# A change to a kernel

A Trainium2 kernel in raw Bass. Each change is traced through the code before it is run; then its result is given, and at the end why.

## The inputs

From the reference program:

~~~python
kernel_name = 'mk_gnn_resnorm_d4_gnn_r8_89de73'
~~~

The reference program's inputs, by name, type and shape:

~~~text
x: float32 [12500, 64]
src: int32 [200000]
dst: int32 [200000]
edge_type_33: int32 [200000]
edge_weight1: float32 [200000, 1]
L0_gnn_relation_emb: float32 [32, 64]
L1_gnn_msg_W: float32 [2, 64, 129]
L1_gnn_msg_b: float32 [2, 64]
L1_gnn_gru_Wih: float32 [2, 192, 64]
L1_gnn_gru_bih: float32 [2, 192]
L1_gnn_gru_Whh: float32 [2, 192, 64]
L1_gnn_gru_bhh: float32 [2, 192]
L2_gnn_W1_l: float32 [64, 16]
L2_gnn_b1: float32 [16]
L2_gnn_W1_r: float32 [64, 16]
L2_gnn_W2_l: float32 [16, 64]
L2_gnn_b2: float32 [64]
L2_gnn_W2_r: float32 [16, 64]
L3_gnn_W1_l: float32 [128, 64]
L3_gnn_b1: float32 [128]
L3_gnn_W1_r: float32 [128, 64]
L3_gnn_W2_l: float32 [64, 128]
L3_gnn_b2: float32 [64]
L3_gnn_W2_r: float32 [64, 128]
~~~

## The kernel

This version passes the check below. Parts that the changes do not touch are left out, as marked.

~~~python
import concourse.bass as bass
from concourse import mybir
from contextlib import ExitStack
FP32 = mybir.dt.float32
BF16 = mybir.dt.bfloat16
I32 = mybir.dt.int32
I16 = mybir.dt.int16
ALU = mybir.AluOpType
ACT = mybir.ActivationFunctionType
AX = mybir.AxisListType
P = 128
D = 64
N = 12500
NB = -(-N // P)
LAST = N - (NB - 1) * P
E = 200000
EP, EC = 125, E // 125
R = 32
G = 32
QG = G // 4
HG = G // 2
ANSWERS = 6
MIXES = 3
UNROLL = 5
GROUPS = 52
TILES = GROUPS * G
assert TILES >= E // P + NB and GROUPS % 2 == 0
ITERS = GROUPS // 2
assert (ITERS - 1) % UNROLL == 0
W = D + 2
TW = 104
C_EE, C_NE, C_IN, C_A, C_PP, C_OM, C_IO, C_KC = range(96, TW)
RW = D + 3
CH = 5
HC = 40
NCH = HC // CH
GITERS = EC // HC // 2
HI, LO = 13, 8
PARTS = 5
PC = EC // PARTS
assert PC % CH == 0 and HI * LO >= NB
KB = 7
NITERS = NB // KB
assert NITERS * KB == NB and NITERS % 2 == 0
LC = 2 * KB
LNC = NB // LC
MIN_NORM = 1e-15
MAX_NORM = 1.0 - 0.004
ARTANH_MAX = 1.0 - 1e-7
RICCI = 1e-7
LN_EPS = 1e-5
PASSES = 8
AHEAD = (2, 2)
SLOTS = 56
def build(nc, a, out):
    ctx = ExitStack()
    with ctx:
        def sb(name, shape, dt=FP32):
# ... lines 59 to 65 stand in the diff
        head_hots = nc.dram_tensor("head_hots", (2 * GROUPS, P, HG * P), FP32, kind="Internal").ap()
        table_hyp = nc.dram_tensor("table_hyp", (NB * P, TW), FP32, kind="Internal").ap()
        table_lin = nc.dram_tensor("table_lin", (NB * P, D), FP32, kind="Internal").ap()
        x_room = sb("xs", [P, NB, D])
        xs = x_room[:, 0:NB, :]
        acc = sb("acc", [P, NB + 2, D])
        tab = sb("tab", [P, NB, TW])
        rows = sb("rows", [P, 2, G, TW])
        onehot = sb("onehot", [P, 2, G, P])
        head0 = sb("head0", [P, G, TW])
        rel0 = sb("rel0", [P, G, RW])
        msg = sb("msg", [P, G, D])
        type_hot = sb("type_hot", [P, 2, G, R])
        sel_t = sb("sel_t", [P, 2, 4 * P])
        pay = sb("pay", [P, 2, G, 4], I32)
        sc = sb("sc", [P, SLOTS, G])
        blocks = sb("blocks", [1, TILES], I16)
        firsts = sb("firsts", [1, 2 * GROUPS], I16)
        degree = sb("degree", [P, NB, 2])
        stat = sb("stat", [P, 6, NB])
        iota = sb("iota", [P, P])
        ident = sb("ident", [P, P])
        before = sb("before", [P, P], BF16)
        notbefore = sb("notbefore", [P, P], BF16)
        ones_bf = sb("ones_bf", [P, P], BF16)
        zeros_bf = sb("zeros_bf", [P, P], BF16)
        relT = sb("relT", [D, R])
        relblk = sb("relblk", [P, 4, RW])
        flat_x = x_room[:, :, :].rearrange("p b d -> p (b d)")
        head = [head0[:, :, :], flat_x[:, 0:G * TW].rearrange("p (t c) -> p t c", c=TW)]
        rel = [rel0[:, :, :], flat_x[:, G * TW:G * (TW + RW)].rearrange("p (t c) -> p t c", c=RW)]
        type_t = flat_x[:, 0:QG * P].rearrange("p (q e) -> p q e", e=P)
        flat_rel = rel0[:, :, :].rearrange("p t c -> p (t c)")
        w_c1 = flat_rel[:, 0:2 * P].rearrange("p (l c) -> p l c", l=2)
        w_c2 = flat_rel[:, 2 * P:4 * P].rearrange("p (l c) -> p l c", l=2)
        w_u = flat_rel[:, 7 * P:10 * P].rearrange("p (t c) -> p t c", t=2)
        w_x = flat_rel[0:D + 3, 10 * P:14 * P].rearrange("p (t c) -> p t c", t=2)
        b_c1 = flat_rel[:, 4 * P:4 * P + 2]
        b_c2 = flat_rel[:, 5 * P:6 * P].rearrange("p (l c) -> p l c", l=2)
        flat_head = head0[:, :, :].rearrange("p t c -> p (t c)")
        w_msg = flat_head[0:D, 14 * D:18 * D].rearrange("p (t c) -> p t c", t=2)
        w_cnt_room = flat_head[0:D + 1, 18 * D:18 * D + 2 * (D + 3)]
        w_cnt = w_cnt_room.rearrange("p (t c) -> p t c", t=2)
        w_ih = flat_head[0:D + 1, 2 * D:8 * D].rearrange("p (t d) -> p t d", t=2)
        w_hh = flat_head[0:D + 1, 8 * D:14 * D].rearrange("p (t d) -> p t d", t=2)
        flat_rows = rows[:, :, :, :].rearrange("p a b c -> p (a b c)")
        big = flat_rows[:, 0:NB * D].rearrange("p (b d) -> p b d", d=D)
        y = tab[:, :, :].rearrange("p a b -> p (a b)")[:, 0:NB * D].rearrange("p (b d) -> p b d", d=D)
        flat_hot = onehot[:, :, :, :].rearrange("p a b c -> p (a b c)")
        hist = flat_hot.bitcast(BF16)[0:EP, 0:2 * HC * NB].rearrange("p (h c b) -> p h c b", h=2, b=NB)
        flat_tab = tab[:, :, :].rearrange("p a b -> p (a b)")
        edges_in = acc[:, :, :].rearrange("p a b -> p (a b)").bitcast(I32)[0:EP, 0:4 * EC].rearrange("p (k c) -> p k c", k=4)
        later = flat_hot.bitcast(BF16)[0:EP, 2 * HC * NB:4 * HC * NB].rearrange("p (h c b) -> p h c b", h=2, b=NB)
        stage = flat_rows.bitcast(I32)[:, 0:2 * HC * 4].rearrange("p (h c k) -> p h c k", h=2, k=4)
        keyf = [flat_rows.bitcast(BF16)[0:EP, 800 + EC * k:800 + EC * k + EC] for k in range(2)]
        addr = flat_rows.bitcast(I32)[:, 2100:2100 + 2 * HC].rearrange("p (h c) -> p h c", h=2)
        posf = flat_rows[0:EP, 2200:2200 + HC]
        posi = flat_rows.bitcast(I32)[0:EP, 2250:2250 + 4 * HC].rearrange("p (k c) -> p k c", k=4)
        picked = flat_rows[0:EP, 2500:2500 + CH * NB].rearrange("p (c b) -> p c b", b=NB)
        start_f = flat_rows[:, 3000:3000 + CH * NB].rearrange("p (c b) -> p c b", b=NB)
        count_f = flat_rows[:, 3500:3500 + CH * NB].rearrange("p (c b) -> p c b", b=NB)
        bucket = flat_rows[:, 4000:4000 + 6 * NB].rearrange("p (k b) -> p k b", b=NB)
        bucket_i = flat_rows.bitcast(I32)[:, 4600:4600 + 2 * NB].rearrange("p (k b) -> p k b", b=NB)
        TPP = TILES // P
        tile_no = flat_rows[:, 4800:4800 + TPP]
        tile_blk = flat_rows[:, 4820:4820 + TPP]
        tile_off = [flat_rows.bitcast(I16)[:, 2 * (4840 + 20 * k):2 * (4840 + 20 * k) + TPP] for k in range(2)]
        tile_first = [flat_rows.bitcast(I16)[:, 2 * (4848 + 20 * k):2 * (4848 + 20 * k) + TPP] for k in range(2)]
        tile_cmp = flat_rows[:, 4900:4900 + TPP * NB].rearrange("p (t b) -> p t b", b=NB)
        flat_msg = msg[:, :, :].rearrange("p a b -> p (a b)")
        fill = flat_msg.bitcast(I32)[:, 0:G * 4].rearrange("p (t k) -> p t k", k=4)
        rel_sq = flat_msg[:, 512:512 + 4 * D].rearrange("p (a b) -> p a b", b=D)
        early = head0[:, :, :].rearrange("p t c -> p (t c)")
        key_early = early.bitcast(I32)[0:EP, 0:EC]
        type_early = early.bitcast(BF16)[0:EP, 2 * EC:3 * EC]
        key_hot = early.bitcast(BF16)[0:EP, 0:HC * P].rearrange("p (c n) -> p c n", n=P)
# ... lines 142 to 160 left out
        sq_early = flat_hot[:, 4000:4000 + HB * D].rearrange("p (b d) -> p b d", d=D)
        q_in = flat_hot[:, 4000:4000 + KB * P].rearrange("p (b c) -> p b c", c=P)
        q_turned = flat_hot[:, 5000:5000 + KB * P].rearrange("p (b c) -> p b c", c=P)
        pair = [ctx.enter_context(nc.psum_tensor(f"pair{i}", [P, 1024], FP32)) for i in range(4)]
        bank = [pair[i // 2][:, 512 * (i % 2):512 * (i % 2) + 512] for i in range(8)]
        ps_sel, ps_head = (bank[0], bank[2]), bank[3]
        ps_types, ps_rel = bank[0], (bank[3], bank[0])
        ps_iota = bank[1][:, 0:P]
        ps_mix = bank[1][:, P:2 * P].rearrange("p (k t) -> p k t", k=4)
        ps_weight = bank[0][:, 0:NB]
        ps_half = [p[:, :] for p in pair[2:4]]
        ps_sort_iota = bank[2][:, 3 * P:4 * P]
        ps_degree = [bank[7][:, P * k:P * k + NB] for k in range(2)]
        ps_total = [bank[0], bank[3]]
        ps_digits = bank[4][0:CH * HI, 0:CH * LO]
        ps_q = [(bank[4], bank[5], bank[6]), (bank[0], bank[1], bank[2])]
        tick = {k: sem(f"tick_{k}") for k in ("sp", "pool", "dve", "act", "pe")}
        arrived = sem("arrived")
        loads = sem("loads")
        consts_here = sem("consts_here")
        src_here = sem("src_here")
        fill_here = sem("fill_here")
        edges_here = sem("edges_here")
        filled = sem("filled")
        rows_here = sem("rows_here")
        classes_ready = sem("classes_ready")
        stores = sem("stores")
        cleared = sem("cleared")
        x_again = sem("x_again")
        S = {}
        for k in range(2):
            for n in ("hist_counted", "count_hot", "start_ready", "ranked", "rank_read", "staged", "hot_ready", "key_hot", "degree_read"):
                S[n, k] = sem(f"{n}_{k}")
            S["sent", k] = [sem(f"sent_{k}_{h}") for h in range(2)]
            for n in ("norms_asked", "norms_done", "q_staged", "q_transposed", "q_copied", "q_made", "q_kept"):
                S[n, k] = sem(f"{n}_{k}")
        loaded = [sem(f"loaded_{h}") for h in range(2)]
        rel_moved = [sem(f"rel_moved_{h}") for h in range(2)]
        hot_moved = [[sem(f"hot_moved_{h}_{u}") for u in range(2)] for h in range(2)]
        transposed, sel_copied = sem("transposed"), sem("sel_copied")
        TURNS = GROUPS * QG
        types_made, types_turned, types_kept, rel_made, rel_kept = (
            sem(x) for x in ("types_made", "types_turned", "types_kept", "rel_made", "rel_kept"))
        hot_made, rows_free, accumulated, scattered = (sem(x) for x in ("hot_made", "rows_free", "accumulated", "scattered"))
        LOADED, HOT, FREE, ADDED, SUMMED = ITERS * 16, GROUPS * 2, GROUPS + 2, GROUPS * 2 + 2, GROUPS * 2
        for n in range(PASSES):
            if n < 2:
                S["gathered", n] = [sem(f"gathered_{n}_{h}") for h in range(2)]
                for m in ("fetched", "fetch_copied", "asked", "answered", "coefficients", "mixed"):
                    S[m, n] = sem(f"{m}_{n}")
        for n in range(3):
            for m in ("blk_staged", "blk_transposed", "blk_copied", "blk_made", "blk_act", "blk_act2", "blk_back"):
                S[m, n + 10] = sem(f"{m}_{n}")
        halves_gathered = [[[sem(f"half_gathered_{n}_{h}_{u}") for u in range(2)] for h in range(2)] for n in range(2)]
        blk_mid, blk_mid_kept, weights_made, weights_kept = (sem(x) for x in ("blk_mid", "blk_mid_kept", "weights_made", "weights_kept"))
        normed, centred, squared = (sem(x) for x in ("normed", "centred", "squared"))
        block = ctx.enter_context(nc.Block())
        EPB = 5
        def over(v, w):
            return v.unsqueeze(2).to_broadcast([v.shape[0], v.shape[1], w])
        def meet(eng, k):
            eng.drain().then_inc(arrived, 1)
            eng.wait_ge(arrived, EPB * k)
        def await_reg(eng, who, s, v):
            eng.wait_ge(s, v)
            eng.sem_inc(tick[who], 1)
        HALF_HERE = HG * 16
        def rows_half(m, h, u):
            return halves_gathered[(m - 2) // 3][h][u], (m - 2) % 3 * ITERS * HALF_HERE
        def half(u):
# ... lines 231 to 237 stand in the diff
                     "pass4", "c0a", "pass5", "c0b", "pass6", "c1a", "pass7", "c1b"):
            BN[name] = b_next
            b_next += 1
        slot = iter(range(SLOTS))
        def run(n):
            q = [next(slot) for _ in range(n)][0]
            return sc[:, q:q + n, :]
        Q4, T1, T2, BB, BA, CC, CN, YU, NR, RD = (run(n) for n in (4, 2, 2, 2, 2, 4, 2, 2, 2, 2))
        PA, PB, MS, EW, EO, SQ, RS, LN = (run(n) for n in (2, 2, 2, 4, 4, 2, 2, 2))
        S1, YM, DN = BB, T1, T2
        US, KD, XY, DD, DP, DC, U1, U2, U3, N2, A1, B1 = (run(1)[:, 0, :] for _ in range(12))
        @block.sync
        def _(sp):
            sp.dma_start(edges_in[:, 0, :], a["src"]).then_inc(src_here, 16)
            sp.dma_start(fill, a["no_edge"]).then_inc(fill_here, 16)
            for t, name in ((iota, "iota"), (ident, "ident")):
                sp.dma_start(t[:, :], a[name]).then_inc(consts_here, 16)
            for k, name in ((1, "dst"), (2, "edge_type_33")):
                sp.dma_start(edges_in[:, k, :], a[name]).then_inc(edges_here, 16)
            sp.dma_start(edges_in[:, 3, :].bitcast(FP32), a["edge_weight1"]).then_inc(edges_here, 16)
            sp.wait_ge(fill_here, 16)
            with sp.Fori(0, GROUPS) as g:
                for k in range(2):
                    sp.dma_start(pv[k][bass.ds(g, 1)].rearrange("a q t k -> (a q) t k"), fill).then_inc(filled, 16)
            sp.wait_ge(cleared, 1)
            sp.dma_start(relT[:, :], a["relT"]).then_inc(loads, 16)
            for j in range(4):
                sp.dma_start(relblk[R * j:R * j + R, j, 0:D], a["L0_gnn_relation_emb"]).then_inc(loads, 16)
            sp.dma_start(tab[:, 0:NB - 1, 0:D], a["x"][0:(NB - 1) * P, :].rearrange("(b p) d -> p b d", p=P)).then_inc(loads, 16)
            sp.dma_start(tab[0:LAST, NB - 1, 0:D], a["x"][(NB - 1) * P:N, :]).then_inc(loads, 16)
            stored = 0
            for k in range(2):
                sp.wait_ge(S["start_ready", k], 1)
                sp.dma_start(block_rows[k].rearrange("k (p t) -> (k p) t", p=P), tile_off[k]).then_inc(stores, 16)
                sp.dma_start(first_rows[k].rearrange("k (p t) -> (k p) t", p=P), tile_first[k]).then_inc(stores, 16)
                stored += 32
            sp.wait_ge(stores, stored)
            def load_rowoff(k):
                sp.dma_start(blocks[0:1, :], block_rows[k]).then_inc(rows_here, 16)
                sp.dma_start(firsts[0:1, :], first_rows[k].rearrange("k (n t) -> k n t", t=HG)[:, :, 0],
                             allow_slow_non_contiguous=True).then_inc(rows_here, 16)
                sp.wait_ge(rows_here, 32 * (k + 1))
            def load_pay(k, i, h):
                sp.dma_start(pay[:, h, :, :],
                             pv[k][bass.ds(2 * i + h, 1)].rearrange("a q t k -> (a q) t k")).then_inc(loaded[h], 16)
            def load_rel(i, h):
                sp.dma_start(rel[h].rearrange("p t c -> p (t c)"),
                             rel_rows[bass.ds(2 * i + h, 1)].rearrange("a q c -> (a q) c")).then_inc(rel_moved[h], 16)
            def store_rel(i, h):
                await_reg(sp, "sp", rel_kept, 2 * QG * i + (QG * h + QG))
                sp.dma_start(rel_rows[bass.ds(2 * i + h, 1)].rearrange("a q c -> (a q) c"),
                             rel[h].rearrange("p t c -> p (t c)")).then_inc(rel_moved[h], 16)
            def store_hot(i, h, u):
                await_reg(sp, "sp", types_made, 6 * i + (3 * h + u + 2))
                sp.dma_start(head_hots[bass.ds(4 * i + (2 * h + u), 1)].rearrange("a q c -> (a q) c"), hot_half[u]).then_inc(hot_moved[h][u], 16)
            def load_hot(m, i, h, u, free):
                if free:
                    await_reg(sp, "sp", scattered, 4 * i + (m * SUMMED + 2 * h + u - 3))
                sp.dma_start(onehot[:, h, half(u), :].rearrange("p t n -> p (t n)"),
                             head_hots[bass.ds(4 * i + (2 * h + u), 1)].rearrange("a q c -> (a q) c")).then_inc(hot_moved[h][u], 16)
            def types_pair(i, free):
                for h in range(2):
                    if free:
                        await_reg(sp, "sp", types_made, 6 * i + 3 * (h - 1))
                    load_pay(0, i, h)
                for h in range(2):
                    for u in range(2):
                        store_hot(i, h, u)
                for h in range(2):
                    store_rel(i, h)
# ... lines 308 to 310 left out
            def run_pass(m, k):
# ... lines 312 to 316 left out
                with sp.Fori(1, ITERS) as i:
                    for h in range(2):
                        if m < 2:
                            await_reg(sp, "sp", S["gathered", m][h], i * (G * 16))
# ... lines 321 to 334 left out
            def store_table(dst, srcv):
                nonlocal stored
                sp.dma_start(dst.rearrange("(b p) c -> p b c", p=P), srcv).then_inc(stores, 16)
                stored += 16
                sp.wait_ge(stores, stored)
            def store_steps(dst, srcv, s, before_):
                nonlocal stored
                v = dst.rearrange("(b p) c -> p b c", p=P)
# ... lines 343 to 356 left out
            for h in range(2):
                sp.wait_ge(S["sent", 0][h], GITERS * HC * 16)
# ... lines 359 to 365 left out
            for h in range(2):
                sp.wait_ge(rel_moved[h], LOADED)
                for u in range(2):
                    sp.wait_ge(hot_moved[h][u], LOADED)
            meet(sp, BN["prep0"])
            first_lists(0)
            run_pass(0, 0)
            first_lists(0)
            store_steps(table_hyp, tab, S["q_kept", 1], 0)
            meet(sp, BN["hop0"])
            run_pass(1, 0)
            first_lists(0)
            sp.wait_ge(cleared, 2)
            sp.dma_start(xs[:, 0:NB - 1, :], a["x"][0:(NB - 1) * P, :].rearrange("(b p) d -> p b d", p=P)).then_inc(x_again, 16)
            sp.dma_start(xs[0:LAST, NB - 1, :], a["x"][(NB - 1) * P:N, :]).then_inc(x_again, 16)
            for t in range(2):
                sp.dma_start(w_cnt[0:D, t, D + 1:D + 2], a["msg_b"][t]).then_inc(x_again, 16)
                sp.dma_start(w_cnt[0:D, t, D + 2:D + 3], a["msg_We"][t]).then_inc(x_again, 16)
                sp.dma_start(w_msg[:, t, :], a["msg_Wx"][t]).then_inc(x_again, 16)
                sp.dma_start(w_ih[0:D, t, :], a["WihT"][t]).then_inc(x_again, 16)
                sp.dma_start(w_ih[D:D + 1, t, :], a["L1_gnn_gru_bih"][t:t + 1, :]).then_inc(x_again, 16)
                sp.dma_start(w_hh[0:D, t, :], a["WhhT"][t]).then_inc(x_again, 16)
                sp.dma_start(w_hh[D:D + 1, t, :], a["L1_gnn_gru_bhh"][t:t + 1, :]).then_inc(x_again, 16)
            for l, (h, names) in enumerate(((16, ("L2_gnn_W1_l", "L2_gnn_W1_r", "L2_gnn_W2_l", "L2_gnn_W2_r", "L2_b1c")),
                                            (128, ("L3_W1_lT", "L3_W1_rT", "L3_W2_lT", "L3_W2_rT", "L3_b1c")))):
                sp.dma_start(w_c1[0:D, l, 0:h], a[names[0]]).then_inc(x_again, 16)
                sp.dma_start(w_c1[D:P, l, 0:h], a[names[1]]).then_inc(x_again, 16)
                sp.dma_start(w_c2[0:h, l, 0:D], a[names[2]]).then_inc(x_again, 16)
                sp.dma_start(w_c2[0:h, l, D:P], a[names[3]]).then_inc(x_again, 16)
                sp.dma_start(b_c1[0:h, l:l + 1], a[names[4]]).then_inc(x_again, 16)
            sp.dma_start(b_c2[:, 0, :], a["L2_gnn_b2"].partition_broadcast(P)).then_inc(x_again, 16)
            sp.dma_start(b_c2[:, 1, :], a["L3_gnn_b2"].partition_broadcast(P)).then_inc(x_again, 16)
            store_normed(0)
            meet(sp, BN["hop1"])
            run_pass(2, 0)
            first_lists(0)
            store_steps(table_lin, y, S["blk_back", 10], 1)
            meet(sp, BN["gru0"])
            run_pass(3, 0)
            first_lists(1)
            load_rowoff(1)
            store_normed(1)
            meet(sp, BN["gru1"])
            for l in range(2):
                run_pass(4 + 2 * l, 1)
                first_lists(1)
                store_steps(table_lin, big, S["blk_back", 12], l * NITERS)
                meet(sp, BN[f"c{l}a"])
                run_pass(5 + 2 * l, 1)
                if l == 0:
                    first_lists(1)
                    store_normed(2)
                    meet(sp, BN["c0b"])
                else:
                    for c in range(LNC):
                        sp.wait_ge(normed, 3 * LNC + (c + 1))
                        whole = LC * c + LC if c + 1 < LNC else NB - 1
                        sp.dma_start(out[LC * c * P:whole * P, :].rearrange("(b p) d -> p b d", p=P), xs[:, LC * c:whole, :]).then_inc(stores, 16)
                    sp.dma_start(out[(NB - 1) * P:N, :], xs[0:LAST, NB - 1, :]).then_inc(stores, 16)
                    stored += 16 * LNC + 16
                    sp.wait_ge(stores, stored)
                    meet(sp, BN["c1b"])
        @block.gpsimd
        def _(pool):
            pool.wait_ge(filled, 2 * GROUPS * 16)
            for k in range(2):
                sent = S["sent", k]
                with pool.Fori(0, GITERS) as i:
                    for h in range(2):
                        await_reg(pool, "pool", S["staged", k], 2 * i + (h + 1))
# ... lines 436 to 443 stand in the diff
            meet(pool, BN["prep0"])
            def gather(m, i, h):
                await_reg(pool, "pool", loaded[h], 16 * i + ((m + 1) * LOADED + 16))
                await_reg(pool, "pool", rows_free, 2 * i + (m * FREE + h + 1))
                for t in range(G):
                    pool.indirect_dma_start(
                        out=rows[:, h, t, :], out_offset=None, in_=table_hyp[:, :],
                        in_offset=bass.IndirectOffsetOnAxis(ap=pay[:, h, t, 0:1], axis=0)).then_inc(S["gathered", m][h], 16)
            def gather_half(m, i, h, u):
                if u == 0:
                    await_reg(pool, "pool", loaded[h], 16 * i + ((m + 1) * LOADED + 16))
                await_reg(pool, "pool", scattered, 4 * i + (m * SUMMED + 2 * h + u - 3))
                for t in range(HG * u, HG * u + HG):
                    pool.indirect_dma_start(
                        out=rows[:, h, t, 0:D], out_offset=None, in_=table_lin[:, :],
                        in_offset=bass.IndirectOffsetOnAxis(ap=pay[:, h, t, 0:1], axis=0)).then_inc(rows_half(m, h, u)[0], 16)
            def mix(m, g, h):
                for u in range(2):
                    rl = rel[h][:, half(u), 0:D]
                    if u == 0:
                        await_reg(pool, "pool", S["coefficients", m], MIXES * g + 1)
                    nc.gpsimd.tensor_tensor(rl, rl, over(EO[:, 3, half(u)], D), ALU.mult).then_inc(S["mixed", m], 1)
            def run_pass(m):
                if m < 2:
                    gather(m, 0, 0)
                    gather(m, 0, 1)
                    with pool.Fori(0, ITERS - 1) as i:
                        for h in range(2):
                            mix(m, 2 * i + h, h)
                            gather(m, i + 1, h)
                    mix(m, GROUPS - 2, 0)
                    mix(m, GROUPS - 1, 1)
                else:
                    with pool.Fori(0, ITERS) as i:
                        for h in range(2):
                            for u in range(2):
                                gather_half(m, i, h, u)
                for h in range(2):
                    if m < 2:
                        pool.wait_ge(S["gathered", m][h], ITERS * G * 16)
                    else:
                        for u in range(2):
                            here, past = rows_half(m, h, u)
                            pool.wait_ge(here, ITERS * HALF_HERE + past)
                meet(pool, BN[f"pass{m}"])
            run_pass(0)
            meet(pool, BN["hop0"])
            run_pass(1)
            meet(pool, BN["hop1"])
            run_pass(2)
            meet(pool, BN["gru0"])
            run_pass(3)
            meet(pool, BN["gru1"])
            for l in range(2):
                run_pass(4 + 2 * l)
                meet(pool, BN[f"c{l}a"])
                run_pass(5 + 2 * l)
                meet(pool, BN[f"c{l}b"])
        @block.tensor
        def _(pe):
            def count(k, hot_, h, first):
                for c in range(NCH):
                    last = nc.tensor.matmul(ps_total[k][:, 0:CH * NB], ones_bf[0:EP, :],
                                            hot_[:, h, c * CH:c * CH + CH, :].rearrange("p c b -> p (c b)"),
                                            start=first and c == 0, stop=False, skip_group_check=True)
                last.then_inc(S["hist_counted", k], 1)
            place = bank[1]
            def place_from_start(k):
                pe.wait_ge(S["start_ready", k], 1)
                nc.tensor.matmul(place[0:EP, 0:CH * NB], ident[:, 0:EP], start_f.rearrange("p c b -> p (c b)"),
# ... lines 514 to 523 left out
            def degrees(k, i, h, first):
                await_reg(pe, "pe", S["key_hot", k], 2 * i + (h + 1))
                for c in range(HC):
# ... lines 527 to 645 left out
            def fetch_group(m, i, h):
# ... lines 647 to 649 left out
                for q in range(QG):
                    pe.load(regs, blocks[0:1, bass.ds(g * G + 4 * q, 4)])
# ... lines 652 to 654 left out
            def load_sums(g, u, blocks_, first):
                pe.load(blocks_, blocks[0:1, bass.ds(g * G + HG * u, HG)])
# ... lines 657 to 815 left out
        def _(act):
# ... lines 817 to 851 left out
            def run_pass(m):
# ... lines 853 to 874 left out
                def group(g, h, ahead):
# ... lines 876 to 883 left out
                    nc.scalar.activation(LN[:, 0, :], A1, ACT.Ln, bias=iota[:, 1:2], scale=1.0)
                    nc.scalar.activation(LN[:, 1, :], A1, ACT.Ln, bias=iota[:, 1:2], scale=-1.0).then_inc(S["answered", m], 1)
# ... lines 886 to 969 left out
                s, done = 12, l * NITERS
                def turned(step, h):
                    await_reg(act, "act", S["blk_transposed", s], step + (done + 1))
                    copy_turned(s, h, False)
                def hidden(step, h, after):
                    await_reg(act, "act", blk_mid, step + (done + 1))
                    if after:
                        await_reg(act, "act", S["blk_made", s], step + (done - 1))
                    for b, w in ((0, 4), (4, KB - 4)):
                        last = nc.scalar.activation(st_hTs[h][:, b:b + w, :], bank[2 + b // 4][:, 0:w * P].rearrange("p (b c) -> p b c", c=P),
                                                    ACT.Relu, bias=b_c1[:, l:l + 1])
                    last.then_inc(blk_mid_kept, 1)
                turned(0, 0)
                turned(1, 1)
                hidden(0, 0, False)
                turned(2, 0)
                hidden(1, 1, False)
                with act.Fori(0, NITERS // 2 - 2) as i:
                    for h in range(2):
                        turned(2 * i + (h + 3), 1 - h)
                        hidden(2 * i + (h + 2), h, True)
                turned(NITERS - 1, 1)
                for step in (NITERS - 2, NITERS - 1):
                    hidden(step, step % 2, True)
            run_pass(2)
            gru(0)
            meet(act, BN["gru0"])
            run_pass(3)
            gru(1)
            meet(act, BN["gru1"])
            for l in range(2):
                run_pass(4 + 2 * l)
                conv(l)
                meet(act, BN[f"c{l}a"])
                run_pass(5 + 2 * l)
                square(4 + l, y)
                act.wait_ge(S["blk_act2", 12], l + 1)
                nc.scalar.activation(stat[:, 1, :], stat[:, 0, :], ACT.Sqrt).then_inc(S["blk_act", 12], 1)
                meet(act, BN[f"c{l}b"])
        @block.vector
        def _(dve):
            V = nc.vector
            def tt(o, x, y_, op, last=True):
                r = V.tensor_tensor(o, x, y_, op)
                if last:
                    dve.drain()
                return r
            def ts(o, x, c1, op1, c2=None, op2=None):
                if op2 is None:
                    V.tensor_scalar(o, x, c1, None, op1)
                else:
                    V.tensor_scalar(o, x, c1, c2, op1, op2)
                dve.drain()
            def stt(o, x, c, y_, o1, o2):
                V.scalar_tensor_tensor(out=o, in0=x, scalar=c, in1=y_, op0=o1, op1=o2)
                dve.drain()
            def recip(o, x):
                V.reciprocal(o, x)
                dve.drain()
            def rsum(o, x):
                V.reduce_sum(o, x, axis=AX.X)
                dve.drain()
            V.memset(relblk[:], 0.0)
            V.memset(tab[64:128, NB - 1, 0:D], 0.0)
            V.memset(ones_bf[:, :], 1.0)
            V.memset(zeros_bf[:, :], 0.0)
            V.memset(stage, 0)
            dve.drain().then_inc(cleared, 1)
            dve.wait_ge(consts_here, 32)
            V.tensor_copy(ps_sort_iota, iota[:, :])
            tt(start_f.rearrange("p c b -> p (c b)")[:, 0:P], ident[:, :], iota[:, :], ALU.mult)
# ... lines 1041 to 1047 stand in the diff
            V.tensor_scalar(tile_no, iota[:, 0:TPP], bucket[:, 0, 0:1], None, ALU.add)
            dve.drain()
            V.tensor_copy(stat[:, 5, 0:TPP], tile_no)
            def make_hist(k, hot_, h, c0):
                V.tensor_tensor(hot_[:, h, :, :], over(keyf[k][:, bass.ds(c0, HC)], NB),
                                ps_sort_iota[0:EP, 0:NB].unsqueeze(1).to_broadcast([EP, HC, NB]), ALU.is_equal)
            def make_key(k):
                V.tensor_scalar(key_early, edges_in[:, k, :], 7, None, ALU.arith_shift_right)
                dve.drain()
                V.tensor_copy(keyf[k], key_early)
                dve.drain()
            def starts(k):
                if k == 0:
                    dve.wait_ge(S["hist_counted", 0], PARTS)
                    V.tensor_tensor(by_class.rearrange("p (c v w) -> p c v w", c=CH, v=HI),
                                    ps_digits.rearrange("p (c w) -> p c w", c=CH).unsqueeze(2).to_broadcast([CH * HI, CH, HI, LO]),
                                    ident[0:CH * HI, 0:CH * HI].rearrange("p (c v) -> p c v", c=CH).unsqueeze(3).to_broadcast([CH * HI, CH, HI, LO]),
                                    ALU.mult)
                    dve.drain().then_inc(classes_ready, 1)
                dve.wait_ge(S["hist_counted", k], 2 * GITERS if k else PARTS + 1)
                V.tensor_copy(count_f.rearrange("p c b -> p (c b)"), ps_total[k][:, 0:CH * NB])
                dve.drain()
                rsum(bucket[:, 1, :], count_f.rearrange("p c b -> p b c"))
                ts(bucket[:, 2, :], bucket[:, 1, :], float(P - 1), ALU.add)
                V.tensor_copy(bucket_i[:, 0, :], bucket[:, 2, :])
                dve.drain()
                V.tensor_scalar(bucket_i[:, 1, :], bucket_i[:, 0, :], 7, None, ALU.arith_shift_right)
                dve.drain()
                V.tensor_scalar(bucket[:, 2, :], bucket_i[:, 1, :], 1, None, ALU.max)
                V.memset(bucket[:, 3, :], 1.0)
                dve.drain()
                V.tensor_tensor_scan(bucket[:, 4, :], bucket[:, 3, :], bucket[:, 2, :], 0.0, ALU.mult, ALU.add)
                dve.drain()
                tt(bucket[:, 5, :], bucket[:, 4, :], bucket[:, 2, :], ALU.subtract)
                ts(start_f[:, 0, :], bucket[:, 5, :], float(P), ALU.mult)
                for c in range(1, CH):
                    tt(start_f[:, c, :], start_f[:, c - 1, :], count_f[:, c - 1, :], ALU.add)
                tt(tile_cmp, over(stat[:, 5, 0:TPP], NB), bucket[:, 4, :].unsqueeze(1).to_broadcast([P, TPP, NB]), ALU.is_ge)
                rsum(tile_blk, tile_cmp)
                ts(tile_blk, tile_blk, float(NB - 1), ALU.min)
                V.tensor_copy(tile_off[k], tile_blk)
                V.tensor_scalar(tile_first[k], tile_blk, float(NB - HG), None, ALU.min)
                dve.drain().then_inc(S["start_ready", k], 1)
            def rank(k, i, h):
                c0 = i * (2 * HC) + h * HC
                make_hist(k, hist, h, c0)
                dve.drain().then_inc(S["hot_ready", k], 1)
                await_reg(dve, "dve", S["sent", k][h], i * (HC * 16))
                V.tensor_copy(stage[0:EP, h, :, 0], edges_in[:, 1 - k, bass.ds(c0, HC)])
                V.tensor_scalar(stage[0:EP, h, :, 1], edges_in[:, k, bass.ds(c0, HC)], P - 1, None, ALU.bitwise_and)
                V.tensor_copy(stage[0:EP, h, :, 2], edges_in[:, 2, bass.ds(c0, HC)])
                V.tensor_copy(stage[0:EP, h, :, 3].bitcast(FP32), edges_in[:, 3, bass.ds(c0, HC)].bitcast(FP32))
                dve.drain()
                for c in range(NCH):
                    await_reg(dve, "dve", S["ranked", k], (2 * i + h) * NCH + (c + 1))
                    V.tensor_tensor(picked, bank[1][0:EP, 0:CH * NB].rearrange("p (c b) -> p c b", b=NB),
                                    hist[:, h, c * CH:c * CH + CH, :], ALU.mult).then_inc(S["rank_read", k], 1)
                    dve.drain()
                    rsum(posf[:, c * CH:c * CH + CH], picked)
                V.tensor_copy(posi[:, 0, :], posf)
                dve.drain()
                V.tensor_scalar(posi[:, 1, :], posi[:, 0, :], P - 1, 5, ALU.bitwise_and, ALU.logical_shift_left)
                V.tensor_scalar(posi[:, 2, :], posi[:, 0, :], 7, G - 1, ALU.arith_shift_right, ALU.bitwise_and)
                V.tensor_scalar(posi[:, 3, :], posi[:, 0, :], -(P * G), None, ALU.bitwise_and)
                dve.drain()
                V.tensor_tensor(posi[:, 1, :], posi[:, 1, :], posi[:, 2, :], ALU.bitwise_or)
                dve.drain()
                V.tensor_tensor(addr[0:EP, h, :], posi[:, 1, :], posi[:, 3, :], ALU.bitwise_or)
                dve.drain().then_inc(S["staged", k], 1)
                await_reg(dve, "dve", S["degree_read", k], 2 * i + h)
                V.tensor_tensor(key_hot, over(stage[0:EP, h, :, 1], P),
                                ps_sort_iota[0:EP, :].unsqueeze(1).to_broadcast([EP, HC, P]), ALU.is_equal)
# ... lines 1120 to 1144 left out
            stt(type_early, none_early, float(R), type_early, ALU.mult, ALU.add)
# ... lines 1146 to 1148 left out
            for h in range(2):
                rank(0, 0, h)
                make_hist(1, later, h, h * HC)
                dve.drain().then_inc(S["count_hot", 1], 1)
            with dve.Fori(1, GITERS) as i:
                for h in range(2):
                    rank(0, i, h)
                    await_reg(dve, "dve", S["hist_counted", 1], 2 * i + (h - 1))
                    make_hist(1, later, h, i * (2 * HC) + h * HC)
                    dve.drain().then_inc(S["count_hot", 1], 1)
            starts(1)
            def squares_early(v, o):
                for b in range(0, NB, HB):
                    tt(sq_early, v[:, b:b + HB, :], v[:, b:b + HB, :], ALU.mult)
# ... lines 1163 to 1168 left out
            def prepare(k):
# ... lines 1170 to 1178 left out
                tt(stat[:, 4, :], stat[:, 2, :], stat[:, 3, :], ALU.mult)
# ... lines 1180 to 1182 left out
                tt(stat[:, 2, :], stat[:, 4, :], stat[:, 4, :], ALU.mult)
                tt(stat[:, 2, :], stat[:, 2, :], stat[:, 0, :], ALU.mult)
                V.tensor_copy(tab[:, :, C_PP], stat[:, 2, :])
                ts(stat[:, 3, :], stat[:, 2, :], -1.0, ALU.mult, 1.0, ALU.add)
# ... lines 1187 to 1201 left out
            def types(i, h, turned=True):
# ... lines 1203 to 1205 left out
                V.tensor_tensor(type_hot[:, h, :, :], over(pay[:, h, :, 2], R),
                                ps_sort_iota[:, 1:R + 1].unsqueeze(1).to_broadcast([P, G, R]), ALU.is_equal)
# ... lines 1208 to 1215 left out
            for h in range(2):
                dve.wait_ge(S["sent", 0][h], GITERS * HC * 16)
                rank(1, 0, h)
            dve.wait_ge(loads, 7 * 16)
            tt(rel_sq, relblk[:, :, 0:D], relblk[:, :, 0:D], ALU.mult)
# ... lines 1221 to 1249 left out
            def both(v):
                return v.unsqueeze(1).to_broadcast([P, 2, G])
            def four(v):
                return v.unsqueeze(1).to_broadcast([P, 4, G])
            def messages(m, g, h, aside):
# ... lines 1255 to 1260 left out
                MUL, ADD, SUB, MAX, MIN = ALU.mult, ALU.add, ALU.subtract, ALU.max, ALU.min
# ... lines 1262 to 1406 left out
            def make_hot(m, i, h):
                await_reg(dve, "dve", loaded[h], 16 * i + ((m + 1) * LOADED + 16))
                V.tensor_tensor(onehot[:, h, :, :], over(pay[:, h, :, 1], P),
                                ps_iota.unsqueeze(1).to_broadcast([P, G, P]), ALU.is_equal)
# ... lines 1411 to 1415 left out
            def add_half(m, g, u):
                dve.load(reg, firsts[0:1, bass.ds(2 * g + u, 1)])
                at = bass.ds(dve.snap(reg, min_val=0, max_val=NB - HG) * D, HG * D)
                V.tensor_tensor(flat_acc[:, at], flat_acc[:, at], ps_half[u], ALU.add)
# ... lines 1420 to 1427 left out
            def hyp_group(m, i, h, aside):
                await_reg(dve, "dve", S["gathered", m][h], (i + 1) * (G * 16))
# ... lines 1430 to 1432 left out
            def run_pass(m):
                if m < 2:
                    dve.sem_inc(rows_free, 2)
                V.tensor_copy(ps_iota, iota[:, :])
# ... lines 1437 to 1442 left out
                if m < 2:
# ... lines 1444 to 1451 left out
                    def add_only(g):
                        def add(u):
                            sum_made(m, g, u)
                            add_half(m, g, u)
                        return (dve.drain, lambda: add(0), dve.drain, lambda: add(1))
# ... lines 1457 to 1466 left out
                else:
                    if m in (5, 7):
                        tt(y, y, b_c2[:, m // 2 - 2, :].unsqueeze(1).to_broadcast([P, NB, D]), ALU.add)
                        tt(y, y, xs, ALU.add)
# ... lines 1471 to 1480 left out
            def hop(k, n0):
# ... lines 1482 to 1487 left out
                tt(stat[:, 1, :], stat[:, 1, :], stat[:, 2, :], ALU.mult)
                ts(stat[:, 1, :], stat[:, 1, :], 1e-12, ALU.max)
                recip(stat[:, 3, :], stat[:, 1, :])
                tt(stat[:, 2, :], stat[:, 2, :], stat[:, 3, :], ALU.mult)
                tt(tab[:, :, 0:D] if k == 0 else acc[:, 0:NB, :], acc[:, 0:NB, :], over(stat[:, 2, :], D), ALU.mult)
            def layernorm(n, v, ask_s, done_s, done_n):
                rsum(stat[:, 2, :], v)
                ts(stat[:, 2, :], stat[:, 2, :], 1.0 / D, ALU.mult)
# ... lines 1496 to 1499 left out
                ts(stat[:, 0, :], stat[:, 0, :], 1.0 / D, ALU.mult, LN_EPS, ALU.add)
# ... lines 1501 to 1503 left out
                for c in range(LNC):
                    V.tensor_tensor(xs[:, chunk(c), :], v[:, chunk(c), :], over(stat[:, 1, chunk(c)], D), ALU.mult)
# ... lines 1506 to 1510 left out
            tt(stat[:, 3, :], stat[:, 2, :], stat[:, 2, :], ALU.mult)
            tt(stat[:, 0, :], stat[:, 0, :], stat[:, 3, :], ALU.mult)
# ... lines 1513 to 1524 left out
            stt(acc[:, 0:NB, :], tab[:, :, 0:D], 0.5, acc[:, 0:NB, :], ALU.mult, ALU.add)
            stt(acc[:, 0:NB, :], xs, 1.25, acc[:, 0:NB, :], ALU.mult, ALU.add)
            layernorm(0, acc[:, 0:NB, :], S["norms_asked", 1], S["norms_done", 1], 4)
            meet(dve, BN["hop1"])
            def gru(t):
# ... lines 1530 to 1535 left out
                def stage_blocks(step, h, after):
# ... lines 1537 to 1542 left out
                    V.tensor_tensor(st_n[:, :, D:P], xin[:, bl, :], degree[:, bl, 0:1].to_broadcast([P, KB, D]), ALU.mult)
                    dve.drain().then_inc(S["blk_staged", s], 1)
                def finish(step):
# ... lines 1546 to 1548 left out
                    tt(hn, hn, r, ALU.mult)
                    V.tensor_tensor(n, n, hn, ALU.add)
                    dve.drain().then_inc(S["blk_act2", s], 1)
                    V.tensor_tensor(r, xin[:, bl, :], z, ALU.mult)
                    ts(z, z, -1.0, ALU.mult, 1.0, ALU.add)
                    await_reg(dve, "dve", S["blk_act", s], 2 * step + 2)
                    tt(st_o, st_o, z, ALU.mult)
                    V.tensor_tensor(y[:, bl, :], st_o, r, ALU.add)
# ... lines 1557 to 1565 left out
                if t == 1:
                    tt(y, y, xs, ALU.add)
                    layernorm(1, y, S["blk_act2", s], S["blk_act", s], 2 * NITERS + 1)
            def conv_a(l):
# ... lines 1570 to 1572 left out
                def stage_blocks(step, h, after):
# ... lines 1574 to 1576 left out
                    V.tensor_tensor(st_us[h][:, :, 0:D], acc[:, bl, :], stat[:, 4:5, bl].rearrange("p a b -> p b a").to_broadcast([P, KB, D]), ALU.mult)
# ... lines 1578 to 1594 left out
            def conv_b(l):
                s = 12
                tt(acc[:, 0:NB, :], acc[:, 0:NB, :], over(stat[:, 4, :], D), ALU.mult)
                tt(y, y, acc[:, 0:NB, :], ALU.add)
# ... lines 1599 to 1613 left out
def kernel(**inputs):
# ... lines 1615 to 1619 left out
    for k in ("src", "dst", "edge_type_33", "edge_weight1"):
# ... lines 1621 to 1632 left out
    x["iota"] = _np.tile(_np.arange(P, dtype=_np.float32), (P, 1))
    x["ident"] = _np.eye(P, dtype=_np.float32)
    x["no_edge"] = _np.stack([_np.arange(P * G).reshape(P, G), _np.full((P, G), -1), _np.ones((P, G)), _np.zeros((P, G))], 2).astype(_np.int32)
    nc = _bacc.Bacc("TRN2", target_bir_lowering=False, num_devices=1)
    arrays, aps = {}, {}
    for name, v in x.items():
        v = _np.ascontiguousarray(v)
        arrays[f"in_{name}"] = v
        aps[name] = nc.dram_tensor(f"in_{name}", v.shape, _mybir.dt.from_np(v.dtype), kind="ExternalInput").ap()
    out = nc.dram_tensor("out_0", (N, D), _mybir.dt.float32, kind="ExternalOutput").ap()
# ... lines 1643 to 1645 left out
~~~

## The check

Each version is built for the chip and then run in the instruction-level simulator with its race detector on. The run must end, and the outputs must be finite and agree with the reference within bounds. A version can fail by a data race, a semaphore race, a deadlock, NaN or inf, wrong values, a read of memory that it has not written, or a refusal by the build. The simulator fills memory that was never written with NaN and refuses most reads of bytes that still belong to an earlier tile.

## Change 1, to the kernel above

~~~diff
--- before.py
+++ after.py
@@ -59,7 +59,7 @@
             return ctx.enter_context(nc.sbuf_tensor(name, shape, dt))
         def sem(name):
             return ctx.enter_context(nc.semaphore(name))
-        payload = [nc.dram_tensor(f"payload_{k}", (TILES * P, 4), I32, kind="Internal").ap() for k in ("src", "dst")]
+        payload = [nc.dram_tensor(f"payload_{k}", ((TILES + 2 * HC) * P, 4), I32, kind="Internal").ap() for k in ("src", "dst")]
         first_rows = [nc.dram_tensor(f"first_rows_{k}", (1, TILES), I16, kind="Internal").ap() for k in ("src", "dst")]
         block_rows = [nc.dram_tensor(f"block_rows_{k}", (1, TILES), I16, kind="Internal").ap() for k in ("src", "dst")]
         rel_rows = nc.dram_tensor("rel_rows", (GROUPS, P, G * RW), FP32, kind="Internal").ap()
@@ -231,7 +231,7 @@
             return slice(HG * u, HG * u + HG)
         def chunk(c):
             return slice(LC * c, LC * c + LC)
-        pv = [p.rearrange("(g q t) k -> g q t k", q=P, t=G) for p in payload]
+        pv = [p[0:TILES * P, :].rearrange("(g q t) k -> g q t k", q=P, t=G) for p in payload]
         b_next = 1
         BN = {}
         for name in ("prep0", "pass0", "hop0", "pass1", "hop1", "pass2", "gru0", "pass3", "gru1",
@@ -436,8 +436,7 @@
                         for c in range(HC):
                             pool.indirect_dma_start(
                                 out=payload[k][:, :], out_offset=bass.IndirectOffsetOnAxis(ap=addr[:, h, c:c + 1], axis=0),
-                                in_=stage[:, h, c, :], in_offset=None,
-                                bounds_check=TILES * P - 1, oob_is_err=False).then_inc(sent[h], 16)
+                                in_=stage[:, h, c, :], in_offset=None).then_inc(sent[h], 16)
             for k in range(2):
                 for h in range(2):
                     pool.wait_ge(S["sent", k][h], GITERS * HC * 16)
@@ -1041,7 +1040,7 @@
             rsum(stat[:, 0, 0:1], start_f.rearrange("p c b -> p (c b)")[:, 0:P])
             V.tensor_scalar(before[:, :], iota[:, :], stat[:, 0, 0:1], None, ALU.is_gt)
             V.tensor_scalar(notbefore[:, :], iota[:, :], stat[:, 0, 0:1], None, ALU.is_le)
-            V.tensor_scalar(start_f.rearrange("p c b -> p (c b)")[:, 0:2 * HC], iota[:, 0:2 * HC], 0.0, float(TILES * P), ALU.mult, ALU.add)
+            V.tensor_scalar(start_f.rearrange("p c b -> p (c b)")[:, 0:2 * HC], iota[:, 0:2 * HC], float(P), float(TILES * P), ALU.mult, ALU.add)
             V.tensor_scalar(bucket[:, 0, 0:1], stat[:, 0, 0:1], float(TPP), None, ALU.mult)
             dve.drain()
             V.tensor_scalar(addr.rearrange("p h c -> p (h c)"), start_f.rearrange("p c b -> p (c b)")[:, 0:2 * HC], stat[:, 0, 0:1], None, ALU.add)
~~~

### Trace

1. The diff, in order.
 - `payload`: rows grow from TILES * P to (TILES + 2 * HC) * P, for both k.
 - `pv`: views only `p[0:TILES * P, :]`, with the same (g q t) k shape.
 - Scatter: `bounds_check=TILES * P - 1, oob_is_err=False` is dropped; `then_inc(sent[h], 16)` stays.
 - `start_f` seed for `addr`: multiplier 0.0 becomes float(P), so the columns differ.

2. Sizes. N = 12500 gives NB = 98. GROUPS = 52 and G = 32 give TILES = 1664, so TILES * P = 212992. HC = 40, so 2 * HC = 80 and payload has 1744 * 128 = 223232 rows. The growth is 10240 rows of 16 bytes, 160 KiB of DRAM per payload. SBUF does not change.

3. What does `addr` hold? The seed is iota[:, 0:80] * 128 + 212992, so column j holds 212992 + 128j. iota is np.tile(arange(P)), hence column j is j. Then `addr` adds stat[:, 0, 0:1], which is the row sum of ident * iota, the partition number p. So addr[p, j] = 212992 + 128j + p. The maximum is 212992 + 128*79 + 127 = 223231, the last row. All values are below 2^24, so fp32 is exact.

4. Which rows of addr stay at the seed? `rank` writes `addr[0:EP, h, :]` with EP = 125, so partitions 125, 126 and 127 keep the seed. The scatter uses `addr[:, h, c:c + 1]`, all 128 partitions, so three padding rows go out per DMA. Before, their addresses were 212992 + p, past the bound, and were skipped. Now they land in the tail, at row 212992 + 128(40h + c) + p, inside the tensor.

5. Does a destination repeat within one DMA? Partitions 125..127 differ by p, so no. Edge rows 0..124 get positions below 212992: posi is start plus rank, with at most E // P + NB = 1562 + 98 = 1660 tiles, fewer than 1664. No overlap with the tail.

6. Do different DMAs write the same tail rows? Different (h, c) give different 128-row bands, so the 80 DMAs of one trip are disjoint. The same (h, c) recurs on the next trip i + 1: EC = 1600, GITERS = 1600 // 40 // 2 = 20. Is the recurrence ordered? `rank` does `await_reg(dve, "dve", S["sent", k][h], i * (HC * 16))`, waiting until all 40 DMAs of half h from trips 0..i-1 have completed, before rewriting stage and, later, incrementing `staged`. Pool waits `await_reg(pool, "pool", S["staged", k], 2 * i + (h + 1))` before issuing trip i. At i = 1, h = 0: DVE waits sent >= 640, then staged reaches 3, and Pool waits for 3. The chain closes each recurrence through the full completion count. That explains the per-(h, c) bands: constant addresses across c would have been unordered writes to the same three rows.

7. Between k = 0 and k = 1 the payload tensors differ, so tail writes do not meet.

8. What data do the padding rows carry? `V.memset(stage, 0)` covers all 128 partitions, and later writes touch 0:EP only. The source is written before it is read, by `cleared` on DVE and then the `staged` increments.

9. Does anything overwrite addr partitions 125..127? addr is words 2100:2180 of flat_rows. posf at 2200 and posi at 2250:2410 lie beyond. keyf[1] is BF16 elements 2400..4000, words 1200..2000; keyf[0] is words 400..1200. stage is words 0:320. start_f at 3000 and picked at 2500:2990 lie clear. rows is unused by gathers until after the `prep0` meeting.

10. Is the start_f seed overwritten before addr reads it? The seed follows `rsum(stat...)`, which drains; a further drain sits between seed and addr. `before` and `notbefore` read stat and iota only. start_f is later rewritten in `starts`, after addr's drain. The seed's output 80 of 490 elements fits.

11. Does the prefill order matter for the tail? `pv` fill writes rows 0..212991: 52 groups of 4096 rows = 212992, exact for the rearrangement. Pool waits `filled` 2 * GROUPS * 16 = 1664 before scattering. The tail is unfilled but nothing reads it: `load_pay` reads `pv`, sliced. Slicing a contiguous prefix keeps the split valid.

12. Counts of `sent`: each DMA still adds 16, total GITERS * HC * 16 = 12800 as before. Dropping bounds_check removes the skip; every address is legal, so no error arises. The indirect call without bounds has precedent in `gather`.

13. Riskiest new access: the recurring tail writes, closed by `await_reg(dve, "dve", S["sent", k][h], i * (HC * 16))`. All addresses fit, none repeats unordered, and no reader touches the tail. The forecast is a pass.

Verdict before the run: it passes the check (chance of passing: 93 in 100).

### Result

The version passed the check.

## Why change 1 passed

A near version failed with a data race:

~~~text
RaceCondition: Single-core race (core 0)
WRITE(payload_src) without proper synchronization with prior op WRITE(payload_src) that updates sent_0_0 to 16, but this WRITE only waited on sent_0_0 >= 0. Both are SDMA packets (numbered per (queue, engine) ring, over the whole run, in the order their producers registered them): prior is packet #0 on SWDGE queue 0 (qPoolDynamic) engine 15; current is packet #1 on SWDGE queue 0 (qPoolDynamic) engine 15: same ring (engine 15), but no packet from #0 up to (not including) #1 carries DMB or WB, and a bit on the later packet itself orders nothing before it. Remedy: DMB or WB on the earlier packet  [cut]
[cut]
~~~

From that version to this one:

~~~diff
--- before.py
+++ after.py
@@ -60,5 +60,5 @@
         def sem(name):
             return ctx.enter_context(nc.semaphore(name))
-        payload = [nc.dram_tensor(f"payload_{k}", ((TILES + 1) * P, 4), I32, kind="Internal").ap() for k in ("src", "dst")]
+        payload = [nc.dram_tensor(f"payload_{k}", ((TILES + 2 * HC) * P, 4), I32, kind="Internal").ap() for k in ("src", "dst")]
         first_rows = [nc.dram_tensor(f"first_rows_{k}", (1, TILES), I16, kind="Internal").ap() for k in ("src", "dst")]
         block_rows = [nc.dram_tensor(f"block_rows_{k}", (1, TILES), I16, kind="Internal").ap() for k in ("src", "dst")]
@@ -1041,5 +1041,5 @@
             V.tensor_scalar(before[:, :], iota[:, :], stat[:, 0, 0:1], None, ALU.is_gt)
             V.tensor_scalar(notbefore[:, :], iota[:, :], stat[:, 0, 0:1], None, ALU.is_le)
-            V.tensor_scalar(start_f.rearrange("p c b -> p (c b)")[:, 0:2 * HC], iota[:, 0:2 * HC], 0.0, float(TILES * P), ALU.mult, ALU.add)
+            V.tensor_scalar(start_f.rearrange("p c b -> p (c b)")[:, 0:2 * HC], iota[:, 0:2 * HC], float(P), float(TILES * P), ALU.mult, ALU.add)
             V.tensor_scalar(bucket[:, 0, 0:1], stat[:, 0, 0:1], float(TPP), None, ALU.mult)
             dve.drain()
~~~

The scatter sends all 128 partitions of `addr[:, h, c:c + 1]`, but `rank` rewrites only `addr[0:EP, h, :]` with EP = 125. Partitions 125 to 127 keep the seed. In the passing kernel the seed was 212992 + p, and `bounds_check=TILES * P - 1, oob_is_err=False` dropped those rows.

Without the bound they are real writes. The near version's multiplier of 0.0 gives column j the same address as every other column, so each DMA writes the same three rows. The message shows `payload_src` written twice: the prior write takes `sent_0_0` to 16, and the current one waited only for 0. They are likely the first two DMAs of the `for c in range(HC)` loop, which has no wait between issues. Engine 15 is likely the one that carries the padding rows: the DMA page's swizzle of a 128-partition transfer gives it partitions 124 to 127. The rule comes from the message, and the Trainium skill's DMA page agrees: packets on one ring are not ordered as writes.

Here `float(P)` gives row 212992 + 128j + p, up to 223231, and `(TILES + 2 * HC) * P` is 223232 rows, so the bands fit and are disjoint. A band recurs only on the next trip, after `await_reg(dve, "dve", S["sent", k][h], i * (HC * 16))` and then `staged`. The chip was not run.

The trace in hindsight. The forecast was right. Step 6 decided it: the 80 (h, c) bands of one trip are disjoint, and a repeat waits for `sent` to reach 640 at i = 1. It also named the near version's fault, constant addresses across c, which the message confirms.

Recounted: 1744 * 128 = 223232 rows, top address 223231, 20 trips, 12800 per `sent` semaphore, 52 * 4096 = 212992 rows filled.

The pass settles in the simulator that the unbounded scatter is accepted and that slicing `pv` keeps its split valid. Some steps lean on lines left out: the claims that later writes to `stage` touch 0:EP only (step 8), that nothing overwrites `addr` (step 9) and that nothing reads the tail (step 11) are shown only for the printed lines.

To carry over. When a scatter loses the bounds check that skipped its padding rows, work out the address of every padding partition in every DMA issued without a wait between for the earlier one's full completion count, and check that those rows are distinct and inside the tensor.
